# A change to a kernel

A Trainium2 kernel in raw Bass. Each change is traced through the code before it is run; then its result is given, and at the end why.

## The reference

~~~python
import numpy as np
import jax
import jax.numpy as jnp
def _softmax(x, axis=-1):
    return jax.nn.softmax(x, axis=axis)
def _gelu(x):
    return jax.nn.gelu(x, approximate=True)
def _silu(x):
    return jax.nn.silu(x)
def _sigmoid(x):
    return jax.nn.sigmoid(x)
def _layernorm(x, axis=-1, eps=1e-05):
    m = jnp.mean(x, axis=axis, keepdims=True)
    v = jnp.var(x, axis=axis, keepdims=True)
    return (x - m) / jnp.sqrt(v + eps)
def _scatter_add(tgt, idx, src, axis=0):
    return tgt.at[idx].add(src)
def _segment_sum(src, seg, n):
    return jax.ops.segment_sum(src, seg, n)
kernel_name = 'mk_gnn_resnorm_d1_gnn_r8_99b27d'
def setup_inputs(seed: int=0):
    np.random.seed(seed)
    _w = jnp.asarray
    def _rec_inputs():
        import jax
        import jax.numpy as jnp
        _gk = jax.random.key(seed)
        x = -0.0003713 + 1 * jax.random.normal(jax.random.fold_in(_gk, 1), (6250, 128), jnp.float32)
        _s = jax.random.randint(jax.random.fold_in(_gk, 2), (100000,), 0, 6250, jnp.int32)
        _d = jax.random.randint(jax.random.fold_in(_gk, 3), (100000,), 0, 6250, jnp.int32)
        _loop = jnp.arange(6250, dtype=jnp.int32)
        src = jnp.concatenate([_s, _d, _loop])
        dst = jnp.concatenate([_d, _s, _loop])
        _o = jnp.argsort(dst, stable=True)
        src = src[_o]
        dst = dst[_o]
        edge_attr_128 = 5.93493e-05 + 1.00006 * jax.random.normal(jax.random.fold_in(_gk, 11), (206250, 128), jnp.float32)
        return (x, src, dst, edge_attr_128)
    x, src, dst, edge_attr_128 = _rec_inputs()
    def _L0_gnn_setup():
        import jax, jax.numpy as jnp
        import numpy as np
        N_NODES = 12500
        N_EDGES = 75000
        HIDDEN = 128
        key = jax.random.key(seed)
        ks = jax.random.split(key, 12)
        s = 0.05
        x = jax.random.normal(ks[0], (N_NODES, HIDDEN), dtype=jnp.float32)
        edge_index = jax.random.randint(ks[1], (2, N_EDGES), 0, N_NODES, dtype=jnp.int64)
        edge_features = jax.random.normal(ks[2], (N_EDGES, HIDDEN), dtype=jnp.float32)
        global_feat = jax.random.normal(ks[3], (1, HIDDEN), dtype=jnp.float32)
        W_c = jax.random.normal(ks[4], (3 * HIDDEN, HIDDEN), dtype=jnp.float32) * s
        b_c = jnp.zeros((HIDDEN,), dtype=jnp.float32)
        W1 = jax.random.normal(ks[5], (HIDDEN, HIDDEN), dtype=jnp.float32) * s
        b1 = jnp.zeros((HIDDEN,), dtype=jnp.float32)
        W2 = jax.random.normal(ks[6], (HIDDEN, HIDDEN), dtype=jnp.float32) * s
        b2 = jnp.zeros((HIDDEN,), dtype=jnp.float32)
        W3 = jax.random.normal(ks[7], (HIDDEN, HIDDEN), dtype=jnp.float32) * s
        b3 = jnp.zeros((HIDDEN,), dtype=jnp.float32)
        return {'x': x, 'edge_index': edge_index, 'edge_features': edge_features, 'global_feat': global_feat, 'W_c': W_c, 'b_c': b_c, 'W1': W1, 'b1': b1, 'W2': W2, 'b2': b2, 'W3': W3, 'b3': b3}
    _L0_gnn_all = _L0_gnn_setup()
    _L0_gnn_in = {k: v for k, v in _L0_gnn_all.items() if k in ('global_feat', 'W_c', 'b_c', 'W1', 'b1', 'W2', 'b2', 'W3', 'b3')}
    del _L0_gnn_all
    return {'x': x, 'src': src, 'dst': dst, 'edge_attr_128': edge_attr_128, 'L0_gnn_global_feat': _L0_gnn_in['global_feat'], 'L0_gnn_W_c': _L0_gnn_in['W_c'], 'L0_gnn_b_c': _L0_gnn_in['b_c'], 'L0_gnn_W1': _L0_gnn_in['W1'], 'L0_gnn_b1': _L0_gnn_in['b1'], 'L0_gnn_W2': _L0_gnn_in['W2'], 'L0_gnn_b2': _L0_gnn_in['b2'], 'L0_gnn_W3': _L0_gnn_in['W3'], 'L0_gnn_b3': _L0_gnn_in['b3']}
def reference(x, src, dst, edge_attr_128, L0_gnn_global_feat, L0_gnn_W_c, L0_gnn_b_c, L0_gnn_W1, L0_gnn_b1, L0_gnn_W2, L0_gnn_b2, L0_gnn_W3, L0_gnn_b3):
    import jax
    import jax.numpy as jnp
    def _L0_gnn_ref(x, edge_index, edge_features, global_feat, W_c, b_c, W1, b1, W2, b2, W3, b3):
        import jax, jax.numpy as jnp
        import numpy as np
        N_NODES = 12500
        N_EDGES = 75000
        HIDDEN = 128
        n = x.shape[0]
        row = edge_index[0]
        edge_aggr = jnp.zeros((n, HIDDEN), dtype=x.dtype).at[row].add(edge_features)
        reps = n // global_feat.shape[0]
        global_expand = jnp.repeat(global_feat, reps, axis=0)
        combined = jnp.concatenate([x, edge_aggr, global_expand], axis=-1) @ W_c + b_c
        h = jax.nn.softplus(combined @ W1 + b1)
        h = jax.nn.softplus(h @ W2 + b2)
        return h @ W3 + b3
    edge_index = jnp.stack([src, dst])
    x = _layernorm(x + _L0_gnn_ref(x, edge_index, edge_attr_128, L0_gnn_global_feat, L0_gnn_W_c, L0_gnn_b_c, L0_gnn_W1, L0_gnn_b1, L0_gnn_W2, L0_gnn_b2, L0_gnn_W3, L0_gnn_b3), axis=-1)
    return x
_drawn_inputs = setup_inputs
def setup_inputs(seed=0):
    import zlib
    import numpy as np
    out = dict(_drawn_inputs(seed))
    spreads = {'L0_gnn_b_c': (0.0, 0.8),
     'L0_gnn_b1': (0.0, 0.8),
     'L0_gnn_b2': (0.0, 0.303),
     'L0_gnn_b3': (0.0, 0.1)}
    factors = {}
    for name, (base, spread) in spreads.items():
        noise = np.random.default_rng([zlib.crc32(name.encode()), seed]).standard_normal(out[name].shape)
        drawn = base * np.exp(spread * noise) if base else spread * noise
        out[name] = jnp.asarray(drawn.astype(out[name].dtype))
    for name, factor in factors.items():
        out[name] = (out[name] * factor).astype(out[name].dtype)
    return out
~~~

## The kernel

This version passes the check below. Parts that the changes do not touch are left out, as marked.

~~~python
import concourse.bass as bass
from concourse import mybir
from contextlib import ExitStack
def gnn_bucketed_edge_sum_mlp_layernorm(nc, x, xT, src, feats, glob, W_c, b_c, W1, b1, W2, b2, W3, b3, out):
    fp32, f16, bf16, i32 = mybir.dt.float32, mybir.dt.float16, mybir.dt.bfloat16, mybir.dt.int32
    ALU = mybir.AluOpType
    ACT = mybir.ActivationFunctionType
    AX = mybir.AxisListType
    P = 128
    N, D = x.shape
    E = src.shape[0]
    TP = 128
    COLS = E // TP
    REST = E - COLS * TP
    TILES = COLS + 1
    ROWS = 3
    TPB = 2
    NBAT = TILES // TPB
# ... lines 19 to 25 stand in the diff
    XS = 4
# ... lines 27 to 50 stand in the diff
    with ctx:
        def sb(name, shape, dt=fp32):
            return ctx.enter_context(nc.sbuf_tensor(name, shape, dt))
        def sem(name):
            return ctx.enter_context(nc.semaphore(name))
        ident = sb("ident", [P, P + 1])
# ... lines 57 to 59 left out
        ones16 = sb("ones16", [P, P], f16)
        keys_k = sb("keys_k", [P, K], f16)
# ... lines 62 to 77 stand in the diff
        def carve(words, dt=fp32):
            a = arena[:, at[0]:at[0] + words]
            at[0] += words
            return a if dt == fp32 else a.bitcast(dt)
        ids_i = carve(TILES, i32)
        local1 = carve(TILES)
        key16 = carve(TILES // 2, f16)
# ... lines 85 to 110 stand in the diff
        reach = sb("reach", [P, 4, P], bf16)
# ... lines 112 to 120 stand in the diff
        w2 = sb("w2", [P, D])
        w3 = sb("w3", [P, D])
# ... lines 123 to 146 left out
        logv = sb("logv", [P, 2, CH])
# ... lines 148 to 155 stand in the diff
        pads_set = sem("pads_set")
        iota_set = sem("iota_set")
        zeros_set = sem("zeros_set")
        consts_set = sem("consts_set")
        bucket_set = sem("bucket_set")
        masks_set = sem("masks_set")
        tables16_set = sem("tables16_set")
        shifted = sem("shifted")
        keys_made = sem("keys_made")
        local_a = sem("local_a")
# ... lines 166 to 196 stand in the diff
        locals_set = sem("locals_set")
# ... lines 198 to 207 left out
        index_ready = sem("index_ready")
        scattered = [sem(f"scattered{s}") for s in range(4)]
        members_loaded = [sem(f"members_loaded{s}") for s in range(MS)]
        marked = sem("marked")
        summed = sem("summed")
        evicted = sem("evicted")
        added = sem("added")
        weights_loaded = sem("weights_loaded")
        x_loaded = sem("x_loaded")
        xt_loaded = sem("xt_loaded")
        ones_set = sem("ones_set")
# ... lines 219 to 248 left out
        def wait(eng, s, value):
            if not isinstance(value, int) or value > 0:
                eng.wait_ge(s, value)
        def halves(a):
            return [a[:, h * HALF:(h + 1) * HALF] for h in range(2)]
# ... lines 254 to 257 left out
        def _(sp):
            sp.dma_start(ids_i[0:TP, 0:COLS], src_v).then_inc(ids_loaded, 16)
            sp.wait_ge(pads_set, 1)
            sp.dma_start(ids_i[0:REST, COLS:TILES], src[COLS * TP:E].rearrange("(p t) -> p t", t=1))\
              .then_inc(ids_loaded, 16)
            def load(c, s):
                sp.dma_start(feat[0:TP, s, :, 0:D], feats_v[:, bass.ds(c * (CB * TPB), CB * TPB), :])\
# ... lines 265 to 276 stand in the diff
                    wait(sp, moved, (c + 1 - XS) * CB)
                    load(c, s)
            for s in range(XS, 2 * XS):
                sp.wait_ge(moved, (s + 1 - XS) * CB)
                load(s, s - XS)
            with sp.Fori(2, BODIES) as i:
                for s in range(XS):
                    sp.wait_ge(moved, i * BODY + (s + 1 - XS) * CB)
                    load(i * XS + s, s)
            for c in range(BODIES * XS, CHUNKS):
                sp.wait_ge(moved, (c + 1 - XS) * CB)
                if c < CHUNKS - 1:
                    load(c, c % XS)
# ... lines 290 to 299 stand in the diff
                sp.dma_start(xt[:, t0 * NP_:(t0 + nt) * NP_], xT[:, t0 * NP_:(t0 + nt) * NP_])\
                  .then_inc(xt_loaded, 16)
            with sp.Fori(1, STEPS // MS) as i:
                for m in range(MS):
                    sp.wait_ge(summed, i * MS + (m + 1 - MS))
                    load_members(i * MS + m, m)
            for c, (t0, nt) in enumerate(chunks):
                sp.wait_ge(normed, t0 + nt)
# ... lines 308 to 311 left out
            sp.wait_ge(out_sent, 32 * NCH)
        @block.gpsimd
        def _(pool):
            pool.iota(ids_i[:, COLS:TILES], [[0, 1]], base=K * P, channel_multiplier=0).then_inc(pads_set, 1)
            pool.iota(keys_k[:, :], [[1, K]], base=0, channel_multiplier=0,
                      allow_small_or_imprecise_dtypes=True).then_inc(iota_set, 1)
            pool.memset(sums[:, :], 0.0).then_inc(zeros_set, 1)
# ... lines 319 to 345 stand in the diff
                pool.wait_ge(rows_ready, g + 1)
# ... lines 347 to 353 stand in the diff
                    for b in range(CB):
                        scatter(i * BODY + (s * CB + b), i * XS + s, s, b)
            scatter_body(0)
            with pool.Fori(1, BODIES) as i:
                scatter_body(i)
# ... lines 359 to 365 stand in the diff
                pool.wait_ge(evicted, s + 1)
                wait(pool, added, s)
                pool.nop(nofuse=True)
                pool.tensor_tensor(into, into, staged[:, m % 4, :], ALU.add).then_inc(added, 1)
# ... lines 370 to 374 left out
            def normalise(c):
                t0, nt = chunks[c]
                pool.wait_ge(shift_ready, c + 1)
                for t in range(nt):
                    part = xn[:, (t0 + t) * D:(t0 + t + 1) * D]
# ... lines 380 to 384 left out
        def _(dve):
# ... lines 386 to 389 left out
            for h in range(2):
# ... lines 391 to 394 left out
                dve.tensor_copy(key16[0:TP, a:b], local1.bitcast(i32)[0:TP, a:b]).then_inc(keys_made, 1)
            def masks():
                dve.wait_ge(masks_set, 3)
                dve.wait_ge(ones_set, 5)
# ... lines 399 to 410 stand in the diff
                dve.tensor_scalar(of_bucket[0:TP, k % 3, :], key16[0:TP, :], float(k), None, ALU.is_equal)\
# ... lines 412 to 417 left out
            dve.tensor_scalar(local1[0:TP, :], key16[0:TP, :], float(-P), 1.0, ALU.mult, ALU.add).then_inc(local_a, 1)
            dve.wait_ge(local_a, 1)
# ... lines 420 to 506 stand in the diff
                dve.tensor_tensor(hotc[0:TP, s % 2, :, :, :].rearrange("p b t k -> p (b t) k")[:, 0:n, :],
                                  keys_k[0:TP, :].unsqueeze(1).to_broadcast([TP, n, K]),
# ... lines 509 to 521 left out
            def permutation(g, b, c, s):
                wait(dve, moved, g - 3)
                if b == 0:
                    dve.wait_ge(slot_made, c + 1)
                for t in range(TPB):
                    dve.tensor_scalar(perm[0:TP, b, t, :], slot_no[0:TP, :, :].rearrange("p r b -> p (r b)"),
                                      slot_f[0:TP, s % 2, b * TPB + t:b * TPB + t + 1], None, ALU.is_equal)\
# ... lines 529 to 535 stand in the diff
                dve.wait_ge(reach_used, c * CB + n)
                dve.tensor_reduce(index_f[0:SLOTS, s % 2, 0:n],
                                  ps[0:SLOTS, GOTO + s % 2, 0:n * 3].rearrange("p (b j) -> p b j", j=3),
                                  AX.X, ALU.add).then_inc(index_a, 1)
# ... lines 540 to 546 stand in the diff
            for g in range(4):
# ... lines 548 to 576 left out
            dve.tensor_tensor(x3, x3, b3all[0:NP_, :].unsqueeze(1).to_broadcast([NP_, NT, D]), ALU.add)\
               .then_inc(xb_ready, 1)
# ... lines 579 to 585 stand in the diff
            for m in range(MS):
# ... lines 587 to 595 left out
            def residual(c):
                t0, nt = chunks[c]
                part = xn[:, t0 * D:(t0 + nt) * D]
# ... lines 599 to 638 left out
        def _(act):
# ... lines 640 to 645 left out
            act.dma_start(b3row[:, :], b3.rearrange("(a k) -> a k", a=1)).then_inc(weights_loaded, 16)
# ... lines 647 to 663 stand in the diff
                if not isinstance(c, int):
# ... lines 665 to 667 left out
            def take_rows(g, b, c):
                act.wait_ge(moved, g + 1)
                wait(act, scattered[b], c * 16)
# ... lines 671 to 711 left out
            def guess_rstd(c):
# ... lines 713 to 716 left out
                wait(act, shift_ready, c - 1)
                act.activation(guess[0:NP_, c % 2, 0:nt], logv[0:NP_, c % 2, 0:nt], ACT.Exp, scale=-0.5)\
                   .then_inc(guess_ready, 1)
            def evict_sums(s, m):
                act.wait_ge(summed, s + 1)
                wait(act, added, s - 3)
                act.activation(staged[:, m % 4, :], ps[:, m, 0:P], ACT.Copy).then_inc(evicted, 1)
            for m in range(MS):
                evict_sums(m, m)
            with act.Fori(1, STEPS // MS) as i:
                for m in range(MS):
                    evict_sums(i * MS + m, m)
            for step in range(NCH + 4):
                if 0 <= step - 1 < NCH:
                    log1p_exp(0, step - 1)
# ... lines 732 to 736 left out
        def _(pe):
            pe.wait_ge(bucket_set, 2)
# ... lines 739 to 784 stand in the diff
                pe.wait_ge(hot_made, c + 1)
                wait(pe, slot_made, c - 1)
# ... lines 787 to 793 left out
                for b in range(nb):
                    mm = pe.matmul(out_[:, b, :, :], boff1_16[0:K, bass.ds(c * CB + b, 1)].to_broadcast([K, TP]),
# ... lines 796 to 798 left out
            def move(g, b, c, s, turn):
# ... lines 800 to 805 left out
                pe.wait_ge(perm_made, g * TPB + TPB)
                for r in range(ROWS):
                    for t in range(TPB):
                        mm = pe.matmul(ps[0:SLOTS, MOVED + b, r * ROWF:(r + 1) * ROWF],
                                       perm[0:TP, b, t, r * SLOTS:(r + 1) * SLOTS], feat[0:TP, s, b * TPB + t, :], start=(t == 0), stop=(t == TPB - 1))
                mm.then_inc(moved, 1)
            def goto(g, b, c, s):
# ... lines 813 to 824 stand in the diff
            def work(g, b, c, s, turn):
# ... lines 826 to 846 left out
            for part in range(2):
                mm = pe.matmul(ps[:, 4, part * D:(part + 1) * D], wc[:, part, :], eye, start=True, stop=True)
# ... lines 849 to 852 left out
            for part in range(2):
                mm = pe.matmul(ps[:, 5, (2 + part) * D:(3 + part) * D], wcT[:, part, :], w1[:, :],
                               start=True, stop=True)
            mm.then_inc(folded, 1)
# ... lines 857 to 860 left out
            pe.wait_ge(b3_ready, 1)
# ... lines 862 to 870 stand in the diff
            with pe.Fori(1, STEPS // MS) as i:
# ... lines 872 to 923 left out
~~~

## The check

Each version is built for the chip and then run in the instruction-level simulator with its race detector on. The run must end, and the outputs must be finite and agree with the reference within bounds. A version can fail by a data race, a semaphore race, a deadlock, NaN or inf, wrong values, a read of memory that it has not written, or a refusal by the build. The simulator fills memory that was never written with NaN and refuses most reads of bytes that still belong to an earlier tile.

## Change 1, to the kernel above

~~~diff
--- before.py
+++ after.py
@@ -19,7 +19,6 @@
     SLOTS = 120
     K = -(-N // P)
     KS = K + 1
-    LASTROW = 64
     ROWF = D + 1
     BLK = ROWS * ROWF
     CB = 4
@@ -27,24 +26,35 @@
     BODY = CB * XS
     BODIES = (NBAT - 1) // BODY
     CHUNKS = -(-NBAT // CB)
-    HALF = NBAT // 2
-    assert NBAT * TPB == TILES and 2 * HALF == NBAT and HALF <= 512 and KS <= LASTROW and 2 * LASTROW == P
+    STREAMS = CB
+    JB = CHUNKS * STREAMS
+    HALF = JB // 2
+    GAP = ROWS
+    assert NBAT * TPB == TILES and NBAT - HALF <= HALF <= 512
     assert (TP * TPB + K * (ROWS - 1)) // ROWS <= SLOTS <= P and ROWS * ROWF <= 512
     THIRD = {2: 256, 3: 171}[ROWS]
     assert all((n + ROWS - 1) * THIRD >> 9 == -(-n // ROWS) for n in range(TP * TPB + 1))
     MS = 8
-    FULL = NBAT * SLOTS // P
-    SURE = -(-(NBAT * SLOTS - KS * (P - 1)) // P)
-    STEPS = -(-(KS + FULL) // MS) * MS
-    FULLS = STEPS - KS
-    FHALF = -(-FULLS // 2)
+    QR = 4
+    TROWS = QR * P
+    TSHIFT = 9
+    assert TROWS == 1 << TSHIFT
+    STEPS = -(-((E + K * (STREAMS * GAP + TROWS - 1)) // TROWS) // MS) * MS
+    SPARE = 512
+    ZROWS = 48
+    ZEROS = -(-(TROWS - 1 + GAP) // ZROWS)
+    DROWS = STEPS * TROWS + STREAMS * SPARE + ZEROS * ZROWS
+    UNIT = 3
+    RUNITS = ROWF // UNIT
+    assert ROWF % UNIT == 0 and SLOTS * ROWS + ROWS <= SPARE and DROWS * RUNITS < 1 << 24 and STEPS <= 512
     NP_ = 125
     NT = N // NP_
     assert NP_ * NT == N
     EPS = 1e-5
     feats_v = feats[0:COLS * TP, :].rearrange("(p t) f -> p t f", t=COLS)
     src_v = src[0:COLS * TP].rearrange("(p t) -> p t", t=COLS)
-    buckets = nc.dram_tensor("buckets", (STEPS * P, BLK), fp32, kind="Internal").ap()
+    buckets = nc.dram_tensor("buckets", (DROWS, ROWF), fp32, kind="Internal").ap()
+    units = buckets.rearrange("r (u w) -> (r u) w", w=UNIT)
     x_v = x.rearrange("(t p) f -> p t f", p=NP_)
     out_v = out.rearrange("(t p) f -> p t f", p=NP_)
     ctx = ExitStack()
@@ -62,16 +72,12 @@
         block_no = sb("block_no", [P, P], f16)
         slot_no = sb("slot_no", [P, ROWS, SLOTS], f16)
         node_no = sb("node_no", [P, P], f16)
-        tile_no = sb("tile_no", [P, FULLS], f16)
-        part_no = sb("part_no", [P, 1])
-        part_node = sb("part_node", [P, 1])
-        blocks_rest = sb("blocks_rest", [P, 1])
-        both16 = sb("both16", [P, 2, LASTROW], f16)
-        upper16 = sb("upper16", [P, 2, LASTROW], f16)
-        upper = sb("upper", [P, 2, LASTROW])
-        used16 = sb("used16", [P, KS], f16)
+        tile_no = sb("tile_no", [P, STEPS], f16)
+        part_row = sb("part_row", [P, 1])
+        gap_rows = sb("gap_rows", [P, 1])
+        zero_no = sb("zero_no", [P, ZEROS])
         differ = sb("differ", [P, KS])
-        arena_words = max(2 * TILES + TILES // 2 + XS * CB * TPB * ROWF + 4 * TPB * ROWS * SLOTS + 4 * BLK + 7 * NBAT + FULLS,
+        arena_words = max(2 * TILES + TILES // 2 + XS * CB * TPB * ROWF + 4 * TPB * ROWS * SLOTS + 4 * BLK + 6 * JB + STEPS,
                           N + 3 * 4 * 4 * NP_)
         arena = sb("arena", [P, arena_words + 64])
         at = [0]
@@ -85,26 +91,23 @@
         feat = carve(XS * CB * TPB * ROWF).rearrange("p (s t f) -> p s t f", s=XS, f=ROWF)
         perm = carve(4 * TPB * ROWS * SLOTS).rearrange("p (s t n) -> p s t n", s=4, t=TPB)
         rows = carve(4 * BLK).rearrange("p (s n) -> p s n", s=4)
-        border = carve(NBAT)
-        count_f = carve(NBAT)
-        before_f = carve(NBAT)
-        tmp_f = carve(NBAT)
-        tmp_i = carve(NBAT, i32)
-        whole16 = carve(NBAT // 2, f16)
-        boff16 = carve(NBAT // 2, f16)
-        boff1_16 = carve(NBAT // 2, f16)
-        infull16 = carve(NBAT // 2, f16)
-        starts16 = carve(-(-FULLS // 2), f16)[:, 0:FULLS]
+        border = carve(JB)
+        count_f = carve(JB)
+        incl_f = carve(JB)
+        tmp_f = carve(JB)
+        tmp_i = carve(JB, i32)
+        whole16 = carve(JB // 2, f16)
+        boff1_16 = carve(JB // 2, f16)
+        starts16 = carve(-(-STEPS // 2), f16)[:, 0:STEPS]
         assert at[0] <= arena_words + 64
-        goto3 = sb("goto3", [P, NBAT, 3], bf16)
+        goto3 = sb("goto3", [P, JB, 3], bf16)
         hotc = sb("hotc", [P, 2, CB, TPB, K], f16)
         of_bucket = sb("of_bucket", [P, 3, TILES], f16)
         to_bucket = sb("to_bucket", [P, 2 * K - 1], f16)
         small = sb("small", [P, 12])
         small_i = sb("small_i", [P, 2], i32)
-        small16 = sb("small16", [P, 2], f16)
-        goto_s = sb("goto_s", [P, 2])
-        goto_s3 = sb("goto_s3", [P, 3], bf16)
+        small16 = sb("small16", [P, 1], f16)
+        zero_at = sb("zero_at", [P, ZEROS + STREAMS - 1], i32)
         window = sb("window", [1, STEPS], i32)
         slot_f = sb("slot_f", [P, 2, CB * TPB])
         picked = sb("picked", [P, CB * TPB, K])
@@ -112,9 +115,9 @@
         index_f = sb("index_f", [P, 2, CB])
         index = sb("index", [P, XS, CB], i32)
         sums = sb("sums", [P, KS * P])
-        zero_src = sums[:, 0:10 * BLK]
-        members = sb("members", [P, MS, BLK])
-        mark = sb("mark", [P, 4, ROWS, P])
+        zero_src = sums[:, 0:ZROWS * ROWF]
+        members = sb("members", [P, MS, QR * ROWF])
+        mark = sb("mark", [P, 4, QR, P])
         staged = sb("staged", [P, 4, P])
         wc = sb("wc", [P, 3, D])
         w1 = sb("w1", [P, D])
@@ -148,8 +151,7 @@
         guess = sb("guess", [P, 2, CH])
         newt = sb("newt", [P, 2, 3, CH])
         ps = ctx.enter_context(nc.psum_tensor("ps", [P, 8, 512], fp32))
-        CNT, BOFF, NEED, SMALL = 0, 2, 4, 6
-        BORDER, STEP, WINDOW = 0, 2, 4
+        CNT, BOFF, RISE, SMALL, WINDOW = 0, 2, 4, 6, 7
         MOVED, RANK, GOTO = 0, 4, 6
         LIN1, LIN2, LIN3 = 2, 4, 6
         ids_loaded = sem("ids_loaded")
@@ -166,31 +168,29 @@
         local_made = sem("local_made")
         hot_counts_made = sem("hot_counts_made")
         hot_counted = sem("hot_counted")
+        counts_a = sem("counts_a")
+        counts_b = sem("counts_b")
         thirds_a = sem("thirds_a")
         thirds_b = sem("thirds_b")
         whole_made = sem("whole_made")
         boff_done = sem("boff_done")
-        boff_made = sem("boff_made")
-        need_done = sem("need_done")
-        count_made = sem("count_made")
+        border_made = sem("border_made")
+        boff1_made = sem("boff1_made")
+        gaps_added = sem("gaps_added")
         scanned = sem("scanned")
-        before_made = sem("before_made")
-        small_dve = sem("small_dve")
-        full_made = sem("full_made")
+        tiles_a = sem("tiles_a")
+        tiles_made = sem("tiles_made")
         base_done = sem("base_done")
-        ends_made = sem("ends_made")
-        ends_moved = sem("ends_moved")
-        infull_a = sem("infull_a")
-        infull_made = sem("infull_made")
-        border_done = sem("border_done")
-        border_made = sem("border_made")
-        rise_made = sem("rise_made")
+        base_a = sem("base_a")
+        base_made = sem("base_made")
+        places_a = sem("places_a")
+        places_made = sem("places_made")
         rise_done = sem("rise_done")
         goto_a = sem("goto_a")
-        goto_made = sem("goto_made")
         starts_made = sem("starts_made")
         window_done = sem("window_done")
         window_made = sem("window_made")
+        zero_at_made = sem("zero_at_made")
         zeroed = sem("zeroed")
         feats_loaded = [sem(f"feats_loaded{s}") for s in range(XS)]
         rest_loaded = sem("rest_loaded")
@@ -265,12 +265,6 @@
                   .then_inc(feats_loaded[s], 16)
             for s in range(XS):
                 load(s, s)
-            sp.wait_ge(zeros_set, 1)
-            for lo, hi in ((0, KS), (KS + SURE, STEPS)):
-                for t in range(lo, hi, 10):
-                    n = min(10, hi - t)
-                    sp.dma_start(buckets[t * P:(t + n) * P, :].rearrange("(p n) f -> p (n f)", p=P),
-                                 zero_src[:, 0:n * BLK]).then_inc(zeroed, 16)
             def load_body(i, chunks_now):
                 for s in range(chunks_now):
                     c = i * XS + s
@@ -290,10 +284,12 @@
             s, n = c % XS, (NBAT - c * CB) * TPB - 1
             sp.dma_start(feat[0:REST, s, n, 0:D], feats[COLS * TP:E, :]).then_inc(rest_loaded, 16)
             sp.dma_start(feat[0:TP, s, 0:n, 0:D], feats_v[:, COLS - n:COLS, :]).then_inc(feats_loaded[s], 16)
-            for o in range(4):
-                sp.wait_ge(scattered[o], (NBAT - o + 3) // 4 * 16)
+            for o in range(STREAMS):
+                sp.wait_ge(scattered[o], (NBAT - o + STREAMS - 1) // STREAMS * 16)
             def load_members(s, m):
-                sp.dma_start(members[:, m, :], buckets[bass.ds(s * P, P), :]).then_inc(members_loaded[m], 16)
+                sp.dma_start(members[:, m, :],
+                             buckets[bass.ds(s * TROWS, TROWS), :].rearrange("(p r) f -> p (r f)", r=QR))\
+                  .then_inc(members_loaded[m], 16)
             for m in range(MS):
                 load_members(m, m)
             for t0, nt in chunks:
@@ -319,27 +315,33 @@
             pool.memset(ones16[:, :], 1.0).then_inc(ones_set, 1)
             pool.memset(ones[:, :], 1.0).then_inc(ones_set, 1)
             pool.memset(goto3[:, :, :], 0.0).then_inc(ones_set, 1)
-            pool.memset(upper16[:, :, :], 0.0).then_inc(ones_set, 1)
-            pool.memset(upper[:, :, :], 0.0).then_inc(ones_set, 1)
+            pool.memset(count_f[:, :], 0.0).then_inc(ones_set, 1)
+            pool.memset(tmp_f[:, :], 1.0).then_inc(ones_set, 1)
             pool.memset(tri[:, :], 1.0).then_inc(consts_set, 1)
             pool.memset(ident[:, :], 0.0).then_inc(consts_set, 1)
-            pool.memset(blocks_rest[:, :], 0.0).then_inc(consts_set, 1)
+            pool.memset(gap_rows[:, :], float(GAP)).then_inc(consts_set, 1)
             pool.wait_ge(consts_set, 3)
             pool.affine_select(out=tri[:, :], in_=tri[:, :], compare_op=ALU.is_gt, fill=0.0, base=0,
                                pattern=[[1, P]], channel_multiplier=-1).then_inc(masks_set, 1)
             pool.affine_select(out=ident[:, :], in_=ident[:, :], compare_op=ALU.not_equal, fill=1.0, base=-1,
                                pattern=[[1, P + 1]], channel_multiplier=-1).then_inc(masks_set, 1)
-            pool.affine_select(out=blocks_rest[:, :], in_=blocks_rest[:, :], compare_op=ALU.not_equal,
-                               fill=float(SLOTS), base=-K, pattern=[[0, 1]], channel_multiplier=1)\
+            pool.affine_select(out=gap_rows[:, :], in_=gap_rows[:, :], compare_op=ALU.not_equal,
+                               fill=float(SPARE), base=-K, pattern=[[0, 1]], channel_multiplier=1)\
                 .then_inc(masks_set, 1)
             for t, pattern, base, mult in (
                     (block_no[:, :], [[1, P]], 0, 0), (slot_no[:, :, :], [[1, ROWS], [ROWS, SLOTS]], 1, 0),
-                    (node_no[:, :], [[1, P]], 1, 0), (tile_no[:, :], [[1, FULLS]], 0, 0),
-                    (part_no[:, :], [[0, 1]], 0, 1), (part_node[:, :], [[0, 1]], 0, P),
-                    (window[:, 0:KS], [[P, KS]], 0, 0)):
+                    (node_no[:, :], [[1, P]], 1, 0), (tile_no[:, :], [[1, STEPS]], 0, 0),
+                    (part_row[:, :], [[0, 1]], 0, ROWS), (zero_no[:, :], [[ZROWS, ZEROS]], 0, 0)):
                 pool.iota(t, pattern, base=base, channel_multiplier=mult,
                           allow_small_or_imprecise_dtypes=True).then_inc(iota_set, 1)
-            pool.wait_ge(zeroed, 16 * (-(-KS // 10) + -(-(FULLS - SURE) // 10)))
+            pool.wait_ge(zeros_set, 1)
+            pool.wait_ge(zero_at_made, 2)
+            for z in range(ZEROS + STREAMS - 1):
+                n = (ZROWS if z < ZEROS else GAP) * ROWF
+                pool.indirect_dma_start(
+                    units, bass.IndirectOffsetOnAxis(ap=zero_at[0:K, z:z + 1], axis=0),
+                    zero_src[0:K, 0:n], None).then_inc(zeroed, 16)
+            pool.wait_ge(zeroed, 16 * (ZEROS + STREAMS - 1))
             def scatter(g, c, s, b):
                 if b == 0:
                     pool.wait_ge(index_ready, c + 1)
@@ -347,7 +349,7 @@
                 if not isinstance(g, int):
                     pool.nop(nofuse=True)
                 pool.indirect_dma_start(
-                    buckets, bass.IndirectOffsetOnAxis(ap=index[0:SLOTS, s, b:b + 1], axis=0),
+                    units, bass.IndirectOffsetOnAxis(ap=index[0:SLOTS, s, b:b + 1], axis=0),
                     rows[0:SLOTS, b, :], None).then_inc(scattered[b], 16)
             def scatter_body(i):
                 for s in range(XS):
@@ -359,7 +361,7 @@
             for g in range(BODIES * BODY, NBAT):
                 c = g // CB
                 scatter(g, c, c % XS, g % CB)
-            pool.wait_ge(window_made, 2)
+            pool.wait_ge(window_made, 1)
             def add_sums(s, m):
                 first = pool.value_load(window[0:1, bass.ds(s, 1)], min_val=0, max_val=(KS - 1) * P)
                 into = sums[:, bass.ds(first, P)]
@@ -399,12 +401,6 @@
                 eye = ident[:, 1:P + 1]
                 dve.tensor_copy(tri16[:, :], tri[:, :]).then_inc(tables16_set, 1)
                 dve.tensor_copy(ident16[:, :], eye).then_inc(tables16_set, 1)
-                dve.tensor_copy(both16[:, 0, :], eye[:, 0:LASTROW]).then_inc(tables16_set, 1)
-                dve.tensor_copy(both16[:, 1, :], eye[:, 0:LASTROW]).then_inc(tables16_set, 1)
-                dve.tensor_copy(upper16[:, 1, :], eye[:, 0:LASTROW]).then_inc(tables16_set, 1)
-                dve.tensor_copy(upper[:, 1, :], eye[:, 0:LASTROW]).then_inc(tables16_set, 1)
-                dve.tensor_copy(used16[:, 0:K], eye[:, 0:K]).then_inc(tables16_set, 1)
-                dve.memset(used16[:, K:KS], -1.0).then_inc(tables16_set, 1)
                 dve.tensor_tensor(differ[:, :], eye[:, 0:KS], ident[:, 0:KS], ALU.subtract).then_inc(tables16_set, 1)
             def mark_bucket(k):
                 wait(dve, hot_counted, k - 2)
@@ -420,87 +416,72 @@
             dve.tensor_tensor(local1[0:TP, :], local1[0:TP, :], ids_i[0:TP, :], ALU.add).then_inc(local_a, 1)
             dve.wait_ge(hot_counted, K)
             dve.wait_ge(iota_set, 1)
-            for h, part in enumerate(halves(tmp_i)):
-                dve.tensor_scalar(part[0:K, :], ps[0:K, CNT + h, 0:HALF], float(ROWS - 1), float(THIRD), ALU.add, ALU.mult)\
-                   .then_inc(thirds_a, 1)
-            dve.wait_ge(thirds_a, 2)
+            dve.wait_ge(ones_set, 5)
+            dve.tensor_copy(count_f[0:K, 0:HALF], ps[0:K, CNT, 0:HALF]).then_inc(counts_a, 1)
+            dve.wait_ge(counts_a, 1)
+            dve.wait_ge(counts_b, 1)
+            dve.tensor_scalar(tmp_i[0:K, :], count_f[0:K, :], float(ROWS - 1), float(THIRD), ALU.add, ALU.mult)\
+               .then_inc(thirds_a, 1)
+            dve.wait_ge(thirds_a, 1)
             dve.tensor_single_scalar(tmp_i[0:K, :], tmp_i[0:K, :], 9, ALU.logical_shift_right).then_inc(thirds_b, 1)
             dve.wait_ge(thirds_b, 1)
             dve.tensor_copy(whole16[0:K, :], tmp_i[0:K, :]).then_inc(whole_made, 1)
-            dve.wait_ge(need_done, 2)
-            for h, part in enumerate(halves(count_f)):
-                dve.tensor_scalar(part[0:KS, :], ps[0:KS, NEED + h, 0:HALF], blocks_rest[0:KS, :], None, ALU.add)\
-                   .then_inc(count_made, 1)
-            dve.wait_ge(count_made, 2)
-            dve.wait_ge(tables16_set, 9)
-            dve.memset(tmp_f[0:KS, :], 1.0).then_inc(scanned, 1)
-            dve.wait_ge(scanned, 1)
-            dve.tensor_tensor_scan(before_f[0:KS, :], tmp_f[0:KS, :], count_f[0:KS, :], 0.0, ALU.mult, ALU.add)\
-               .then_inc(scanned, 1)
-            dve.wait_ge(scanned, 2)
-            total = small[0:KS, 0:1]
-            dve.tensor_copy(small_i[0:KS, 0:1], before_f[0:KS, NBAT - 1:NBAT]).then_inc(small_dve, 1)
-            dve.wait_ge(small_dve, 1)
-            dve.tensor_single_scalar(small_i[0:KS, 0:1], small_i[0:KS, 0:1], 7, ALU.logical_shift_right)\
-               .then_inc(small_dve, 1)
-            dve.wait_ge(small_dve, 2)
-            dve.tensor_copy(small16[0:KS, 0:1], small_i[0:KS, 0:1]).then_inc(full_made, 1)
-            dve.tensor_scalar(small[0:KS, 1:2], small_i[0:KS, 0:1], float(P), None, ALU.mult).then_inc(full_made, 1)
-            dve.tensor_tensor(before_f[0:KS, :], before_f[0:KS, :], count_f[0:KS, :], ALU.subtract)\
-               .then_inc(before_made, 1)
-            dve.wait_ge(before_made, 1)
-            dve.wait_ge(full_made, 2)
-            dve.tensor_scalar(tmp_f[0:KS, :], before_f[0:KS, :], -1.0, small[0:KS, 1:2], ALU.mult, ALU.add)\
-               .then_inc(infull_a, 1)
-            dve.wait_ge(infull_a, 1)
-            dve.scalar_tensor_tensor(infull16[0:KS, :], tmp_f[0:KS, :], 0.0, count_f[0:KS, :], ALU.max, ALU.min)\
-               .then_inc(infull_made, 1)
-            dve.wait_ge(boff_made, 2)
-            dve.wait_ge(infull_made, 1)
-            dve.tensor_tensor(count_f[0:KS, :], before_f[0:KS, :], boff16[0:KS, :], ALU.subtract).then_inc(rise_made, 1)
+            dve.wait_ge(masks_set, 3)
+            ends = count_f[0:KS, JB - STREAMS:JB]
+            dve.tensor_scalar(ends, ends, gap_rows[0:KS, :], None, ALU.add).then_inc(gaps_added, 1)
+            dve.wait_ge(gaps_added, 1)
+            by_list, incl_by_list = (a[0:KS, :].rearrange("p (c s) -> p s c", s=STREAMS) for a in (count_f, incl_f))
+            for o in range(STREAMS):
+                wait(dve, scanned, o)
+                dve.tensor_tensor_scan(incl_by_list[:, o, :], tmp_f[0:KS, 0:CHUNKS], by_list[:, o, :],
+                                       0.0 if o == 0 else incl_by_list[:, o - 1, CHUNKS - 1:CHUNKS],
+                                       ALU.mult, ALU.add).then_inc(scanned, 1)
+            dve.wait_ge(scanned, STREAMS)
+            dve.tensor_scalar(small_i[0:KS, 0:1], incl_f[0:KS, JB - 1:JB], float(TROWS - 1), None, ALU.add)\
+               .then_inc(tiles_a, 1)
+            dve.wait_ge(tiles_a, 1)
+            dve.tensor_single_scalar(small_i[0:KS, 0:1], small_i[0:KS, 0:1], TSHIFT, ALU.logical_shift_right)\
+               .then_inc(tiles_a, 1)
+            dve.wait_ge(tiles_a, 2)
+            dve.tensor_copy(small16[0:KS, 0:1], small_i[0:KS, 0:1]).then_inc(tiles_made, 1)
             dve.wait_ge(base_done, 1)
-            dve.tensor_copy(small[0:KS, 2:3], ps[0:KS, SMALL, 0:1]).then_inc(small_dve, 1)
-            dve.wait_ge(small_dve, 3)
-            dve.tensor_scalar(small[0:KS, 3:4], small[0:KS, 2:3], float(P), float(KS * P), ALU.mult, ALU.add)\
-               .then_inc(ends_made, 1)
-            dve.wait_ge(iota_set, 8)
-            dve.tensor_tensor(small[0:KS, 4:5], part_node[0:KS, :], small[0:KS, 1:2], ALU.subtract).then_inc(ends_made, 1)
-            dve.wait_ge(ends_made, 2)
-            dve.tensor_tensor(small[0:KS, 5:6], small[0:KS, 4:5], small[0:KS, 3:4], ALU.subtract).then_inc(ends_made, 1)
-            dve.tensor_scalar(starts16[0:KS, :], tile_no[0:KS, :], small[0:KS, 2:3], None, ALU.is_ge)\
+            dve.tensor_copy(small[0:KS, 0:1], ps[0:KS, SMALL, 0:1]).then_inc(base_a, 1)
+            dve.tensor_scalar(small[0:KS, 1:2], ps[0:KS, SMALL, 0:1], float(TROWS), None, ALU.mult).then_inc(base_made, 1)
+            dve.tensor_scalar(small[0:KS, 2:3], ps[0:KS, SMALL, 0:1], float(TROWS), float(-GAP), ALU.mult, ALU.add)\
+               .then_inc(base_made, 1)
+            dve.wait_ge(base_made, 2)
+            dve.scalar_tensor_tensor(tmp_f[0:KS, :], incl_f[0:KS, :], small[0:KS, 1:2], count_f[0:KS, :],
+                                     ALU.add, ALU.subtract).then_inc(places_a, 1)
+            dve.tensor_tensor(small[0:KS, 3:4], small[0:KS, 2:3], incl_f[0:KS, JB - 1:JB], ALU.add).then_inc(base_made, 1)
+            dve.wait_ge(iota_set, 7)
+            dve.wait_ge(base_made, 3)
+            dve.tensor_scalar(zero_at[0:K, 0:ZEROS], zero_no[0:K, :], small[0:K, 3:4], float(RUNITS), ALU.add, ALU.mult)\
+               .then_inc(zero_at_made, 1)
+            dve.tensor_scalar(zero_at[0:K, ZEROS:ZEROS + STREAMS - 1], incl_f[0:K, JB - STREAMS:JB - 1],
+                              small[0:K, 2:3], float(RUNITS), ALU.add, ALU.mult).then_inc(zero_at_made, 1)
+            dve.wait_ge(places_a, 1)
+            dve.wait_ge(border_made, 2)
+            dve.scalar_tensor_tensor(count_f[0:KS, :], border[0:KS, :], float(-ROWS), tmp_f[0:KS, :],
+                                     ALU.mult, ALU.add).then_inc(places_made, 1)
+            dve.wait_ge(base_a, 1)
+            dve.tensor_scalar(starts16[0:KS, :], tile_no[0:KS, :], small[0:KS, 0:1], None, ALU.is_ge)\
                .then_inc(starts_made, 1)
-            dve.wait_ge(ends_moved, 2)
-            dve.tensor_tensor(small[0:KS, 6:7], small[0:KS, 3:4], ps[0:KS, SMALL, 1:2], ALU.subtract)\
-               .then_inc(small_dve, 1)
-            dve.tensor_copy(goto_s[:, 0:1], ps[:, SMALL, 2:3]).then_inc(small_dve, 1)
-            dve.wait_ge(small_dve, 5)
-            def three_parts(into, value, rest):
-                dve.tensor_copy(into[0], value).then_inc(goto_a, 1)
-                n = three_parts.n
-                dve.wait_ge(goto_a, n + 1)
-                dve.tensor_tensor(rest, value, into[0], ALU.subtract).then_inc(goto_a, 1)
-                dve.wait_ge(goto_a, n + 2)
-                dve.tensor_copy(into[1], rest).then_inc(goto_a, 1)
-                dve.wait_ge(goto_a, n + 3)
-                dve.tensor_tensor(into[2], rest, into[1], ALU.subtract).then_inc(goto_a, 1)
-                three_parts.n += 4
-            three_parts.n = 0
-            three_parts([goto_s3[:, j:j + 1] for j in range(3)], goto_s[:, 0:1], goto_s[:, 1:2])
-            dve.wait_ge(goto_a, 4)
-            dve.tensor_copy(goto3[LASTROW:P, :, :], goto_s3[LASTROW:P, :].unsqueeze(1).to_broadcast([LASTROW, NBAT, 3]))\
-               .then_inc(goto_made, 1)
-            dve.wait_ge(rise_done, 2)
-            for h, part in enumerate(halves(tmp_f)):
-                dve.tensor_scalar(part[0:KS, :], ps[0:KS, STEP + h, 0:HALF], small[0:KS, 6:7], None, ALU.add)\
-                   .then_inc(small_dve, 1)
-            dve.wait_ge(small_dve, 7)
-            three_parts([goto3[0:KS, :, j] for j in range(3)], tmp_f[0:KS, :], before_f[0:KS, :])
+            for h in range(2):
+                rise = ps[0:KS, RISE + h, 0:HALF]
+                rest = halves(tmp_f)[h][0:KS, :]
+                hi, mid, lo = (goto3[0:KS, h * HALF:(h + 1) * HALF, j] for j in range(3))
+                dve.wait_ge(rise_done, h + 1)
+                dve.tensor_copy(hi, rise).then_inc(goto_a, 1)
+                dve.wait_ge(goto_a, 4 * h + 1)
+                dve.tensor_tensor(rest, rise, hi, ALU.subtract).then_inc(goto_a, 1)
+                dve.wait_ge(goto_a, 4 * h + 2)
+                dve.tensor_copy(mid, rest).then_inc(goto_a, 1)
+                dve.wait_ge(goto_a, 4 * h + 3)
+                dve.tensor_tensor(lo, rest, mid, ALU.subtract).then_inc(goto_a, 1)
             dve.wait_ge(goto_a, 8)
-            dve.wait_ge(window_done, 2)
-            for h in range(2):
-                a, b = h * FHALF, min(FULLS, (h + 1) * FHALF)
-                dve.tensor_scalar(window[:, KS + a:KS + b], ps[0:1, WINDOW + h, 0:b - a], -1.0, float(P),
-                                  ALU.add, ALU.mult).then_inc(window_made, 1)
+            dve.wait_ge(window_done, 1)
+            dve.tensor_scalar(window[:, :], ps[0:1, WINDOW, 0:STEPS], -1.0, float(P), ALU.add, ALU.mult)\
+               .then_inc(window_made, 1)
             def hot(c, s):
                 n = TPB * (CB if not isinstance(c, int) else chunk_batches(c))
                 wait(dve, slot_made, c - 1)
@@ -529,7 +510,8 @@
                        .then_inc(perm_made, 1)
             def reached(g, b):
                 wait(dve, reach_used, g - 3)
-                dve.tensor_scalar(reach[:, b, 0:SLOTS], block_no[:, 0:SLOTS], border[:, bass.ds(g, 1)], None, ALU.is_ge)\
+                dve.tensor_scalar(reach[0:KS, b, 0:SLOTS], block_no[0:KS, 0:SLOTS], border[0:KS, bass.ds(g, 1)], None,
+                                  ALU.is_ge)\
                    .then_inc(reach_made, 1)
             def indices(c, s):
                 n = CB if not isinstance(c, int) else chunk_batches(c)
@@ -540,7 +522,8 @@
                 for o in range(4):
                     wait(dve, scattered[o], (c - XS + 1) * 16)
                 dve.wait_ge(index_a, c + 1)
-                dve.tensor_scalar(index[0:SLOTS, s, 0:n], index_f[0:SLOTS, s % 2, 0:n], part_no[0:SLOTS, :], None, ALU.add)\
+                dve.tensor_scalar(index[0:SLOTS, s, 0:n], index_f[0:SLOTS, s % 2, 0:n], part_row[0:SLOTS, :], float(RUNITS),
+                                  ALU.add, ALU.mult)\
                    .then_inc(index_ready, 1)
             dve.wait_ge(border_made, 2)
             hot(0, 0)
@@ -579,7 +562,7 @@
             def mark_nodes(s, m, turn):
                 dve.wait_ge(members_loaded[m], turn * 16 + 16)
                 wait(dve, summed, s - 3)
-                for r in range(ROWS):
+                for r in range(QR):
                     last = dve.tensor_scalar(mark[:, m % 4, r, :], node_no[:, :],
                                              members[:, m, r * ROWF + D:(r + 1) * ROWF], None, ALU.is_equal)
                 last.then_inc(marked, 1)
@@ -647,17 +630,15 @@
             xn_v = xn[:, :].rearrange("p (t f) -> p t f", f=D)
             for a, b in ((0, 112), (112, NP_)):
                 act.dma_start(xn_v[a:b, :, :], x_v[a:b, :, :]).then_inc(x_loaded, 16)
-            for n, into in enumerate((boff16, boff1_16)):
-                for h, part in enumerate(halves(into)):
-                    act.wait_ge(boff_done, h + 1)
-                    if n == 0:
-                        act.activation(part[0:KS, :], ps[0:KS, BOFF + h, 0:HALF], ACT.Copy).then_inc(boff_made, 1)
-                    else:
-                        act.activation(part[0:KS, :], ps[0:KS, BOFF + h, 0:HALF], ACT.Identity, scale=float(ROWS),
-                                       bias=1.0).then_inc(boff_made, 1)
+            act.wait_ge(hot_counted, K)
+            act.wait_ge(ones_set, 5)
+            act.activation(count_f[0:K, HALF:NBAT], ps[0:K, CNT + 1, 0:NBAT - HALF], ACT.Copy).then_inc(counts_b, 1)
             for h, part in enumerate(halves(border)):
-                act.wait_ge(border_done, h + 1)
-                act.activation(part[:, :], ps[:, BORDER + h, 0:HALF], ACT.Copy).then_inc(border_made, 1)
+                act.wait_ge(boff_done, h + 1)
+                act.activation(part[0:KS, :], ps[0:KS, BOFF + h, 0:HALF], ACT.Copy).then_inc(border_made, 1)
+            for h, part in enumerate(halves(boff1_16)):
+                act.activation(part[0:KS, :], ps[0:KS, BOFF + h, 0:HALF], ACT.Identity, scale=float(ROWS), bias=1.0)\
+                   .then_inc(boff1_made, 1)
             def set_locals(c, s):
                 wait(act, moved, (c + 1 - XS) * CB)
                 n = (CB if not isinstance(c, int) else chunk_batches(c)) * TPB
@@ -739,46 +720,29 @@
             for k in range(K):
                 pe.wait_ge(hot_counts_made, k + 1)
                 for h in range(2):
+                    n = (HALF, NBAT - HALF)[h]
                     for t in range(TPB):
-                        mm = pe.matmul(ps[0:K, CNT + h, 0:HALF], to_bucket[0:TP, K - 1 - k:2 * K - 1 - k],
-                                       of_bucket[0:TP, k % 3, h * HALF * TPB:(h + 1) * HALF * TPB]
+                        mm = pe.matmul(ps[0:K, CNT + h, 0:n], to_bucket[0:TP, K - 1 - k:2 * K - 1 - k],
+                                       of_bucket[0:TP, k % 3, h * HALF * TPB:(h * HALF + n) * TPB]
                                        .rearrange("p (j t) -> p j t", t=TPB)[:, :, t],
                                        start=(k == 0 and t == 0), stop=(k == K - 1 and t == TPB - 1))
                 mm.then_inc(hot_counted, 1)
-            pe.wait_ge(tables16_set, 9)
+            pe.wait_ge(tables16_set, 3)
             pe.wait_ge(ones_set, 5)
             pe.wait_ge(whole_made, 1)
             for h, part in enumerate(halves(whole16)):
                 pe.matmul(ps[0:KS, BOFF + h, 0:HALF], tri16[0:K, 0:KS], part[0:K, :], start=True, stop=True)\
                   .then_inc(boff_done, 1)
-            for h, part in enumerate(halves(whole16)):
-                pe.matmul(ps[0:KS, NEED + h, 0:HALF], used16[0:K, :], part[0:K, :], start=True, stop=True)\
-                  .then_inc(need_done, 1)
-            pe.wait_ge(full_made, 1)
+            pe.wait_ge(tiles_made, 1)
             pe.matmul(ps[0:KS, SMALL, 0:1], tri16[0:KS, 0:KS], small16[0:KS, 0:1], start=True, stop=True)\
               .then_inc(base_done, 1)
-            pe.wait_ge(boff_made, 2)
-            pe.wait_ge(infull_made, 1)
-            for h in range(2):
-                pe.matmul(ps[:, BORDER + h, 0:HALF], both16[0:KS, :, :].rearrange("p a k -> p (a k)"),
-                          halves(boff16)[h][0:KS, :], start=True, stop=False)
-                pe.matmul(ps[:, BORDER + h, 0:HALF], upper16[0:KS, :, :].rearrange("p a k -> p (a k)"),
-                          halves(infull16)[h][0:KS, :], start=False, stop=True).then_inc(border_done, 1)
-            pe.wait_ge(boff_made, 4)
-            pe.wait_ge(rise_made, 1)
+            pe.wait_ge(places_made, 1)
             for h, part in enumerate(halves(count_f)):
-                pe.matmul(ps[0:KS, STEP + h, 0:HALF], differ[0:KS, :], part[0:KS, :], start=True, stop=True)\
+                pe.matmul(ps[0:KS, RISE + h, 0:HALF], differ[0:KS, :], part[0:KS, :], start=True, stop=True)\
                   .then_inc(rise_done, 1)
-            pe.wait_ge(ends_made, 3)
-            pe.matmul(ps[0:KS, SMALL, 1:2], ident[0:KS, 0:KS], small[0:KS, 4:5], start=True, stop=True)\
-              .then_inc(ends_moved, 1)
-            pe.matmul(ps[:, SMALL, 2:3], upper[0:KS, :, :].rearrange("p a k -> p (a k)"), small[0:KS, 5:6],
-                      start=True, stop=True).then_inc(ends_moved, 1)
             pe.wait_ge(starts_made, 1)
-            for h in range(2):
-                a, b = h * FHALF, min(FULLS, (h + 1) * FHALF)
-                pe.matmul(ps[0:1, WINDOW + h, 0:b - a], ones16[0:KS, 0:1], starts16[0:KS, a:b], start=True, stop=True)\
-                  .then_inc(window_done, 1)
+            pe.matmul(ps[0:1, WINDOW, 0:STEPS], ones16[0:KS, 0:1], starts16[0:KS, :], start=True, stop=True)\
+              .then_inc(window_done, 1)
             def rank(c, s):
                 nb = CB if not isinstance(c, int) else chunk_batches(c)
                 n = nb * TPB * K
@@ -813,12 +777,11 @@
                 if b == 0:
                     wait(pe, index_a, c - 1)
                 pe.wait_ge(reach_made, g + 1)
-                pe.matmul(ps[0:SLOTS, GOTO + s % 2, b * 3:(b + 1) * 3], reach[:, b, 0:SLOTS],
-                          goto3[:, bass.ds(g, 1), :].rearrange("p g j -> p (g j)"), start=True, stop=True)\
+                pe.matmul(ps[0:SLOTS, GOTO + s % 2, b * 3:(b + 1) * 3], reach[0:KS, b, 0:SLOTS],
+                          goto3[0:KS, bass.ds(g, 1), :].rearrange("p g j -> p (g j)"), start=True, stop=True)\
                   .then_inc(reach_used, 1)
             pe.wait_ge(goto_a, 8)
-            pe.wait_ge(goto_made, 1)
-            pe.wait_ge(border_made, 2)
+            pe.wait_ge(boff1_made, 2)
             rank(0, 0)
             for g in range(5):
                 goto(g, g % CB, g // CB, g // CB)
@@ -862,9 +825,9 @@
             def sum_members(s, m):
                 pe.wait_ge(marked, s + 1)
                 wait(pe, evicted, s + 1 - MS)
-                for r in range(ROWS):
+                for r in range(QR):
                     mm = pe.matmul(ps[:, m, 0:P], members[:, m, r * ROWF:r * ROWF + D], mark[:, m % 4, r, :],
-                                   start=(r == 0), stop=(r == ROWS - 1))
+                                   start=(r == 0), stop=(r == QR - 1))
                 mm.then_inc(summed, 1)
             for m in range(MS):
                 sum_members(m, m)
~~~

### Trace

1. The diff, in its order.
- Constants: LASTROW, FULL, SURE and FULLS go. STREAMS, JB, GAP, QR, TROWS, SPARE, ZROWS, ZEROS, DROWS and RUNITS come. `buckets` becomes (DROWS, ROWF) with a view `units` of 3 words.
- SBUF: the upper/both tables go; `gap_rows`, `zero_no`, `zero_at` and `incl_f` come; `members` and `mark` go from ROWS to QR.
- PSUM: RISE 4-5, SMALL 6, WINDOW 7. Some semaphores go and others come.
- SP: the zeroing DMAs go; load_members reads 512 rows per step.
- Pool: new memsets, iotas, 14 zeroing scatters, and `units` as the scatter target.
- DVE: new counts, scans, bases, places and goto parts. ACT: second half of the counts, border, boff1. PE: fewer matmuls, QR in sum_members.

2. Numbers. N=6250 gives K=49, KS=50. E=206250 gives COLS=1611, REST=42, TILES=1612, NBAT=806, CHUNKS=202, JB=808, HALF=404. STEPS: 206250+49*(12+511)=231877, over 512 gives 453, rounded up to 456. ZEROS=ceil(514/48)=11. DROWS=233472+2048+528=236048; times RUNITS=43 this is 10150064, below 2^24. All asserts hold.

3. Space. The arena's tail goes from 7*806+FULLS to 6*808+456. FULL=755, so FULLS is about 757 and the arena loses about 4380 bytes. `members` gains 4128 and `mark` 2048; `tile_no` and `window` lose about 2000, and the removed tables more. The total shrinks.

4. Are counts complete before use? Pool memsets `count_f` to 0 and `tmp_f` to 1 as the fourth and fifth increments of `ones_set`. DVE writes columns 0:404 and ACT 404:806, both after `ones_set` 5; DVE waits `counts_a` 1 and `counts_b` 1. Columns 806 and 807 stay 0, and (0+2)*171>>9=0. Row 49 stays 0 until `gap_rows` adds SPARE=512. The in-place add on `ends` comes after the `thirds_a` wait, so its earlier reader is done. Closed.

5. Scans. View `"p (c s) -> p s c"` gives 202 columns per stream. Scan o waits `scanned` o, and its initial value is the previous stream's last column. `ends` is column 201 of each stream, so each stream ends with 3 extra rows. `tmp_f=(incl+base*512)-count` is the exclusive place. Its write to `tmp_f` follows `scanned` 4, and `count_f` is overwritten only after `places_a` 1. Closed.

6. Index arithmetic. `count_f = tmp_f - 3*border`, `differ` takes neighbouring differences, and `reach` sums them back, so row = place + 3*(slot-border). The three bf16 parts hold 24 bits. `(index_f+3p)*43` stays below 2^24. The rest bucket starts each stream at 512*o and uses at most 360 rows. Closed by the SPARE assert.

7. Do overlapping scatter writes race? A bucket's last block overhangs by up to 2 rows into the same stream's next batch, 4 batches later. `wait(act, scattered[b], c * 16)` precedes take_rows, and the Pool waits `rows_ready` g+1, so batch g lands before g+4 starts. Another stream is kept away by GAP=3. The zeroing scatters finish first: `pool.wait_ge(zeroed, 16 * (ZEROS + STREAMS - 1))` is 224 for 14 DMAs. Within one zeroing DMA the buckets lie about 4200 rows apart. Closed.

8. Counts of waits. iota: keys_k plus six is 7, and DVE waits 7. `tables16_set`: tri16, ident16, differ is 3. `masks_set` is 3, `consts_set` 3, `goto_a` 8, `window_made` 1, `border_made` 2, `boff1_made` 2. `base_made` reaches 2, then 3. ACT's count copy needs only `hot_counted` and `ones_set`, so no cycle is visible.

9. PSUM banks. DVE reads bank 0 and ACT bank 1 for the counts. ACT reads 2 and 3 after each `boff_done`; PE then writes only 6, 4, 5 and 7. Moves into banks 2-3 come after `boff1_made` 2, rank into 4 after `goto_a` 8. The goto into bank 7 waits `reach_made`, which DVE raises after its window read; the Trainium skill describes the VectorE queue as strict FIFO. `tensor_tensor(rest, rise, hi, ...)` has one PSUM input, as the PSUM page allows. Closed.

10. Which rows does load_members read, and who wrote them? `for m in range(MS)` and `pe.Fori(1, STEPS // MS)` with its SP twin cover steps 0..455, so rows 0..233471 are all read. The writers are the edge scatters, the 11 zeroing DMAs on partitions 0:K (528 rows from each bucket's end) and the 3 gap DMAs. Inside buckets 0..48 every row is covered: 528 is at least 514.

11. Beyond bucket 48? The tiles really used number about (206250+49*12+49*256)/512, near 428. The rest bucket starts at tile base_K, near 428, and covers four tiles, of which at most 360 rows per 512 are written. Tiles from about 433 to 455 receive nothing: bucket 48's zeroing reaches at most 528 rows past its end. STEPS takes the worst case of 511 lost rows in every bucket, so drawn inputs leave such tiles. Every one is nevertheless loaded by SP.

12. Was that covered before? The removed loop zeroed `(KS + SURE, STEPS)` from `zero_src`, precisely the tiles that scatters might not reach. No replacement line writes them. The tensor is `kind="Internal"`, so no input fills it.

13. Where do the values go? If the load lets them through, `members` gets NaN, `mark` compares a NaN key and gives 0, and the matmul forms NaN*0 = NaN in `ps[:, m, 0:P]`. `staged` and `sums` follow. The window for those tiles is (50-1)*128=6272, past N=6250, so output columns would be untouched. The damage to results is confined, but the unwritten read and the NaN on the way are not.

14. Weighing. Ordering, index ranges, space and waits close. The fault is the read of never-written rows of `buckets`, in the last steps of load_members, and it is met on every schedule; if the load lets it through, the NaN it yields reaches PSUM next. The forecast is a failure by unwritten memory, with NaN as the neighbouring label. A pass remains possible only if the simulator tolerates NaN that ends in the discarded columns 6272 and up.

Verdict before the run: it reads memory that it has not written, or goes out of bounds (chance of passing: 20 in 100).

### Result

The version produced NaN or inf.

~~~text
NonfiniteError: buckets has 7095 nan elements, 10.7421875%
~~~

## Trying a fix

Steps 10 to 12 found this. A load of 512 * 129 elements makes 7095 NaN elements, 10.7421875%, exactly 55 whole rows of `buckets`: likely the rest bucket's first tile, mostly covered by bucket 48's overhang. Every tile that can lie past bucket 48 needs zeros.

~~~diff
--- before.py
+++ after.py
@@ -41,7 +41,9 @@
     assert TROWS == 1 << TSHIFT
     STEPS = -(-((E + K * (STREAMS * GAP + TROWS - 1)) // TROWS) // MS) * MS
+    SURE = (E + K * STREAMS * GAP + TROWS - 1) // TROWS
     SPARE = 512
     ZROWS = 48
     ZEROS = -(-(TROWS - 1 + GAP) // ZROWS)
+    TAILS = range(SURE, STEPS, ZROWS // QR)
     DROWS = STEPS * TROWS + STREAMS * SPARE + ZEROS * ZROWS
     UNIT = 3
@@ -266,4 +268,9 @@
             for s in range(XS):
                 load(s, s)
+            sp.wait_ge(zeros_set, 1)
+            for t in TAILS:
+                n = min(ZROWS // QR, STEPS - t)
+                sp.dma_start(buckets[t * TROWS:(t + n) * TROWS, :].rearrange("(p n) f -> p (n f)", p=P),
+                             zero_src[:, 0:n * QR * ROWF]).then_inc(zeroed, 16)
             def load_body(i, chunks_now):
                 for s in range(chunks_now):
@@ -337,4 +344,5 @@
             pool.wait_ge(zeros_set, 1)
             pool.wait_ge(zero_at_made, 2)
+            pool.wait_ge(zeroed, 16 * len(TAILS))
             for z in range(ZEROS + STREAMS - 1):
                 n = (ZROWS if z < ZEROS else GAP) * ROWF
@@ -342,5 +350,5 @@
                     units, bass.IndirectOffsetOnAxis(ap=zero_at[0:K, z:z + 1], axis=0),
                     zero_src[0:K, 0:n], None).then_inc(zeroed, 16)
-            pool.wait_ge(zeroed, 16 * (ZEROS + STREAMS - 1))
+            pool.wait_ge(zeroed, 16 * (len(TAILS) + ZEROS + STREAMS - 1))
             def scatter(g, c, s, b):
                 if b == 0:
~~~

The 49 buckets need at least 206838 rows, so the rest bucket starts no earlier than tile 404; five DMAs zero tiles 404 to 455. Pool waits for 80 before its overlapping zeroing scatters and for 304 before edge scatters, so no stale zero can land later. SP needs only Pool work issued earlier, and SBUF is unchanged. The remaining risk is a value or race fault that the early stop hid. Chance of passing: 85 in 100.

The patched version stopped with an error in the simulator.

~~~text
RuntimeError: Attempt to update semaphore #137 zeroed in software dma but it must start at 0 and instead its value is 80
~~~

### A second try, on top of the first

The run stopped before any read of `buckets` could test the first try. Its cause is not refuted, but its patch fell short by sharing one semaphore. The message names `zeroed` with value 80 where a software DMA needs it to start at 0. The five SP transfers over `TAILS` each add 16, which is 80. Pool then passes `pool.wait_ge(zeroed, 16 * len(TAILS))` and issues its first `indirect_dma_start`, a software DMA, whose update goes to that same `zeroed`. The Trainium skill's page on DMA states the rule: dedicate a semaphore, and it must be 0 at first DMA use. The repair has to count the SP transfers on a semaphore of their own, `tails_zeroed`, and keep both orders: SP zeroing before the Pool zeroing, and that before the edge scatters. The final wait on `zeroed` then returns to the 14 Pool transfers.

~~~diff
--- before.py
+++ after.py
@@ -195,4 +195,5 @@
         zero_at_made = sem("zero_at_made")
         zeroed = sem("zeroed")
+        tails_zeroed = sem("tails_zeroed")
         feats_loaded = [sem(f"feats_loaded{s}") for s in range(XS)]
         rest_loaded = sem("rest_loaded")
@@ -272,5 +273,5 @@
                 n = min(ZROWS // QR, STEPS - t)
                 sp.dma_start(buckets[t * TROWS:(t + n) * TROWS, :].rearrange("(p n) f -> p (n f)", p=P),
-                             zero_src[:, 0:n * QR * ROWF]).then_inc(zeroed, 16)
+                             zero_src[:, 0:n * QR * ROWF]).then_inc(tails_zeroed, 16)
             def load_body(i, chunks_now):
                 for s in range(chunks_now):
@@ -344,5 +345,5 @@
             pool.wait_ge(zeros_set, 1)
             pool.wait_ge(zero_at_made, 2)
-            pool.wait_ge(zeroed, 16 * len(TAILS))
+            pool.wait_ge(tails_zeroed, 16 * len(TAILS))
             for z in range(ZEROS + STREAMS - 1):
                 n = (ZROWS if z < ZEROS else GAP) * ROWF
@@ -350,5 +351,5 @@
                     units, bass.IndirectOffsetOnAxis(ap=zero_at[0:K, z:z + 1], axis=0),
                     zero_src[0:K, 0:n], None).then_inc(zeroed, 16)
-            pool.wait_ge(zeroed, 16 * (len(TAILS) + ZEROS + STREAMS - 1))
+            pool.wait_ge(zeroed, 16 * (ZEROS + STREAMS - 1))
             def scatter(g, c, s, b):
                 if b == 0:
~~~

`tails_zeroed` is raised only by SP and reaches 80; `zeroed` is raised only by Pool's software DMAs, from 0 to 224. Pool waits for both in turn, so the five SP writes still precede every scatter, and tiles 404 to 455 start as zeros. One semaphore is added where the change left two fewer, so their total is an unlikely limit. The main risk is a fault past the member loads, which no run has reached. Chance of passing: 86 in 100.

The patched version passed the check.

The pass confirms that zeroing tiles 404 to 455 on `tails_zeroed` ends both errors; the patched version was not run on a chip. The patch cures the unwritten read and keeps the change's row layout. It gives up the freedom of the Pool's zeroing scatters to start before SP's five writes, and zeroes some rows twice. No run tested the wait on `tails_zeroed` alone. Zeroing from the rest bucket's actual base would be another place to mend.

## Why change 1 failed

The deciding rule is the check's: memory that was never written holds NaN. Before the change, the loop over `((0, KS), (KS + SURE, STEPS))` protected these loads, by zeroing from `zero_src` each tile that no scatter was sure to fill.

On a chip stale DRAM would be read. By the code these tiles add into columns from 6272, past N=6250, so harm is unlikely; the readers of `sums` are left out.

The trace in hindsight. The cause was reached, in steps 10 to 12; the outcome was named an unwritten read, whereas the run reported NaN in `buckets`.

Step 11, "at most 360 rows per 512 are written": the reported load had 457 rows written. If it is the first rest tile, as is likely, bucket 48's zeroing adds rows.

Step 11, "near 428" and "Tiles from about 433": a bucket of 128 nodes takes about 4236 rows, a little over eight tiles, so nearly all of them take nine and the last one about seven. The buckets use about 438 tiles, and the tiles that receive nothing begin about ten later than the step says.

Step 7, "about 4200 rows apart": the buckets start on whole tiles, so their ends lie mostly about 4600 rows apart; the conclusion stands.

Step 12, "precisely the tiles that scatters might not reach": the removed loop also zeroed tiles 0 to 49.

Step 2, "over 512 gives 453": the code's inner `// TROWS` rounds down, so 231877 gives 452; the rounding to a multiple of 8 gives 456 either way.

Step 3, "FULLS is about 757": 808-50 = 758, so the arena loses 4384 bytes, not 4380.

The run stopped at the load of `buckets`, so steps 13 and 14's path through PSUM, and the question whether NaN confined to discarded columns would be tolerated, were not reached. The pass of the patched version bears out that ordering, index ranges, space and waits held.

To carry over. When a change replaces whole-tile zeroing of an Internal DRAM buffer by data-placed zeroing, compare the rows written for the actual counts with every row a fixed worst-case step count still loads, even where the results are discarded.
